# A change to a kernel

A Trainium2 kernel in raw Bass. Each change is traced through the code before it is run; then its result is given, and at the end why.

## The inputs

The reference program's inputs, by name, type and shape:

~~~text
dense_ctx: float32 [1024, 16]
ids: int32 [1024, 32]
tbl_0: float32 [12500, 16]
tbl_1: float32 [1250, 16]
tbl_2: float32 [12500, 16]
tbl_3: float32 [125000, 16]
tbl_4: float32 [12500, 16]
tbl_5: float32 [1250, 16]
tbl_6: float32 [1250, 16]
tbl_7: float32 [1000, 16]
tbl_8: float32 [1000, 16]
tbl_9: float32 [1250, 16]
tbl_10: float32 [12500, 16]
tbl_11: float32 [12500, 16]
tbl_12: float32 [125000, 16]
tbl_13: float32 [125000, 16]
tbl_14: float32 [1250, 16]
tbl_15: float32 [12500, 16]
tbl_16: float32 [12500, 16]
tbl_17: float32 [125000, 16]
tbl_18: float32 [1250, 16]
tbl_19: float32 [1000, 16]
tbl_20: float32 [1000, 16]
tbl_21: float32 [125000, 16]
tbl_22: float32 [125000, 16]
tbl_23: float32 [125000, 16]
tbl_24: float32 [125000, 16]
tbl_25: float32 [1000, 16]
tbl_26: float32 [12500, 16]
tbl_27: float32 [125000, 16]
tbl_28: float32 [12500, 16]
tbl_29: float32 [1250, 16]
tbl_30: float32 [125000, 16]
tbl_31: float32 [1000, 16]
W_top1: float32 [208, 512]
b_top1: float32 [512]
W_top2: float32 [512, 256]
b_top2: float32 [256]
W_top3: float32 [256, 1]
L0_rec_W0: float32 [32, 32, 64]
L0_rec_W1: float32 [32, 64, 64]
L0_rec_W2: float32 [32, 64, 64]
~~~

## The kernel

This version passes the check below.

~~~python
from contextlib import ExitStack
import concourse.bass as bass
from concourse import mybir
F32 = mybir.dt.float32
F32R = mybir.dt.float32r
I32 = mybir.dt.int32
ALU = mybir.AluOpType
ACT = mybir.ActivationFunctionType
AX_X = mybir.AxisListType.X
P = 128
BATCH = 1024
FIELDS = 32
DIM = 16
MAPS = 64
DENSE = 16
HID1, HID2 = 512, 256
ROWS = [12500, 1250, 12500, 125000, 12500, 1250, 1250, 1000, 1000, 1250, 12500, 12500, 125000, 125000, 1250,
        12500, 12500, 125000, 1250, 1000, 1000, 125000, 125000, 125000, 125000, 1000, 12500, 125000, 12500,
        1250, 125000, 1000]
COLS = BATCH * DIM
HALF = 512
PAIR = 2 * HALF
STEPS = COLS // PAIR
STEP_B = BATCH // STEPS
HALF_B = STEP_B // 2
QUART = P // FIELDS
GATHERS = STEP_B // QUART
GROUP = 2
TILES = FIELDS * MAPS // P
POOL_TILES = 3
POOL_RANGES = {1: [13, 14, 15], 2: [13, 14, 15, 12]}
POOL_STEP = len(POOL_RANGES[1]) + len(POOL_RANGES[2])
GROUP_TILES = {1: [range(0, 2), range(2, 4), range(4, 6), range(6, 8), range(8, 10), range(10, 12), range(12, 13)],
               2: [range(0, 2), range(2, 4), range(4, 6), range(6, 8), range(8, 10), range(10, 11), range(11, 12)]}
GROUPS = len(GROUP_TILES[1])
LOADS = GROUP_TILES[1]
TWICE = 4
TWICE_GROUPS = TWICE // GROUP
SHIFT_TILES = 4
SHIFT_GROUPS = SHIFT_TILES // GROUP
SHIFT_RANGES = [range(GROUP * g, GROUP * (g + 1)) for g in range(SHIFT_GROUPS)]
LOW_BEFORE = 3
SHIFT_AT = [0, 1, 2, 3, 8, 9, 10, 11]
FIRST_SHIFT_AT = list(range(5, 13))
SHIFTS_EARLY = 4
X0_BEFORE = 2
POOL_BEFORE = 2
EARLY_GATHERS = 11
FIRST_BANKS = 4
BANKS = 2 * SHIFT_TILES
RING = 4
PER_STEP = 2 * GROUPS + SHIFT_GROUPS
X0_LOADS = 16 * QUART
MLP = ([(1, 0, j) for j in range(HID1 // P)] + [(2, 0, j) for j in range(HID2 // P)] +
       [(1, 1, j) for j in range(HID1 // P)] + [(3, 0, 0)] + [(2, 1, j) for j in range(HID2 // P)] + [(3, 1, 0)])
MLP_EARLY = HID1 // P
MLP_BANKS = 4
def first(s):
    return isinstance(s, int) and s == 0
def cin_tower_kernel(nc, table, ids, id_offset, dense_t, w0_a, w0_b, w0_sq, w1, w2, shifts,
                     wt1_a, wt1_b, bt1, wt2, bt2, wt3, x0_rows, x0_parts, out):
    with ExitStack() as ctx:
        def sb(name, shape, dt=F32):
            return ctx.enter_context(nc.sbuf_tensor(name, shape, dt))
        def bank(name):
            return ctx.enter_context(nc.psum_tensor(name, [P, HALF], F32))
        def sem(name):
            return ctx.enter_context(nc.semaphore(name))
        ids_sb = sb("ids_sb", [P, BATCH // QUART], I32)
        off_sb = sb("off_sb", [P, GATHERS], I32)
        row_first = sb("row_first", [P, 3, GATHERS], I32)
        row_sb = sb("row_sb", [P, 2, GATHERS], I32)
        emb = sb("emb", [P, 2, GATHERS * DIM])
        emb_hi = sb("emb_hi", [P, 2, GATHERS * DIM], F32R)
        emb_lo = sb("emb_lo", [P, 2, GATHERS * DIM], F32R)
        shifts_sb = sb("shifts_sb", [2 * FIELDS, SHIFT_TILES, P], F32R)
        x0hl = sb("x0hl", [2 * FIELDS, PAIR], F32R)
        w0s_sb = sb("w0s_sb", [P, SHIFT_TILES, MAPS])
        wsq_sb = sb("wsq_sb", [P, MAPS])
        w1_sb = sb("w1_sb", [P, TILES, MAPS])
        w2_sb = sb("w2_sb", [P, TILES, MAPS])
        x0x4 = sb("x0x4", [P, PAIR])
        x0sh = sb("x0sh", [P, SHIFT_TILES, PAIR])
        x0bc = sb("x0bc", [P, TILES + TWICE + POOL_TILES, PAIR])
        prod = sb("prod", [P, RING, GROUP, PAIR])
        squares = sb("squares", [P, PAIR])
        pool_prod = sb("pool_prod", [P, len(POOL_RANGES[2]), PAIR])
        shifts_in = pool_prod[0:2 * FIELDS, 0, 0:SHIFT_TILES * P].rearrange("p (t c) -> p t c", c=P)
        w0a_sb = pool_prod[:, 1, 0:SHIFT_TILES * MAPS].rearrange("p (t k) -> p t k", k=MAPS)
        w0b_sb = pool_prod[:, 1, SHIFT_TILES * MAPS:2 * SHIFT_TILES * MAPS].rearrange("p (t k) -> p t k", k=MAPS)
        wsq_in = pool_prod[:, 2, 0:MAPS]
        x1_sb = sb("x1_sb", [P, 2, HALF])
        x2_sb = sb("x2_sb", [P, 2, HALF])
        relu = sb("relu", [P, 3, HALF])
        z = sb("z", [P, 3, STEPS * HALF_B])
        zt_a = x0bc[:, 3, :]
        zt_b = x0bc[0:MAPS + DENSE, 0, :]
        wt1a_sb = x0bc[:, 1, 0:HID1]
        wt1b_sb = x0bc[0:MAPS + DENSE, 1, HID1:2 * HID1]
        wt2_sb = x0bc[:, 2, :].rearrange("p (k n) -> p k n", n=HID2)
        wt3_sb = sb("wt3_sb", [P, HID2 // P])
        bt1_sb = sb("bt1_sb", [P, HID1 // P])
        bt2_sb = sb("bt2_sb", [P, HID2 // P])
        h1 = x0bc[:, 13:15, :].rearrange("p a (b n) -> p (a b) n", b=2)
        h2 = x0bc[:, 15:16, :].rearrange("p a (b n) -> p (a b) n", b=2)
        y_sb = x0bc[96:97, 0, :]
        y0_ps, y1_ps, y2_ps = bank("y0_ps"), bank("y1_ps"), bank("y2_ps")
        shift_ps = bank("shift_ps")
        x1_ps = ctx.enter_context(nc.psum_tensor("x1_ps", [P, 2, HALF], F32))
        x2_ps = ctx.enter_context(nc.psum_tensor("x2_ps", [P, 2, HALF], F32))
        mlp_ps = [y0_ps[:], shift_ps[:], x1_ps[:, 0, :], x1_ps[:, 1, :]]
        ids_in = sem("ids_in")
        weights_in = sem("weights_in")
        mlp_in = sem("mlp_in")
        gathered = [sem(f"gathered{i}") for i in range(2)]
        scratch_out = [sem(f"scratch_out{i}") for i in range(2)]
        x0_in = sem("x0_in")
        x0hl_in = sem("x0hl_in")
        high_done = sem("high_done")
        low_done = sem("low_done")
        shifted = sem("shifted")
        shift_copied = sem("shift_copied")
        bc_in = [sem(f"bc_in{g}") for g in range(GROUPS)]
        bc_pool_in = sem("bc_pool_in")
        w0_ready = sem("w0_ready")
        products = sem("products")
        products_used = sem("products_used")
        pool_products = sem("pool_products")
        pool_products_used = sem("pool_products_used")
        x0_placed = sem("x0_placed")
        squared = sem("squared")
        squares_used = sem("squares_used")
        relu_done = [sem(f"relu{l}_done") for l in range(3)]
        spread_done = [sem(f"spread{l}_done") for l in range(2)]
        copied = [sem(f"copied{l}") for l in range(2)]
        summed = [sem(f"summed{l}") for l in range(3)]
        zt_ready = sem("zt_ready")
        mlp_mm = sem("mlp_mm")
        mlp_act = sem("mlp_act")
        stored = sem("stored")
        def layer0_end(s):
            return SHIFT_GROUPS if first(s) else s * PER_STEP - (GROUPS - SHIFT_GROUPS)
        def layer1_end(s):
            return PER_STEP * s + SHIFT_GROUPS + GROUPS
        def layer2_end(s, last=False):
            return PER_STEP * s + SHIFT_GROUPS + PER_STEP - (SHIFT_GROUPS if last else 0)
        def pool_end(s, l):
            return POOL_STEP * s + (POOL_STEP if l == 2 else len(POOL_RANGES[1]))
        def place(turn, t):
            if turn == 1 and t < TWICE:
                return TILES + t
            if turn == 1 and t >= TILES - POOL_TILES:
                return t + TWICE + POOL_TILES
            return t
        assert PER_STEP % RING == 0
        def slot0(s):
            return 0 if first(s) else (SHIFT_GROUPS + GROUPS) % RING
        SLOT1 = SHIFT_GROUPS % RING
        def slot2(last=False):
            return (SHIFT_GROUPS + GROUPS + (0 if last else SHIFT_GROUPS)) % RING
        def shift_bank(s, k):
            return [shift_ps[:], y1_ps[:], y2_ps[:], x2_ps[:, 0, :]][k % FIRST_BANKS] if first(s) else shift_ps[:]
        block = ctx.enter_context(nc.Block())
        def cols(s):
            return bass.ds(s * PAIR, PAIR)
        @block.sync
        def _(sp):
            sp.dma_start(ids_sb[:], ids).then_inc(ids_in, 16)
            sp.dma_start(off_sb[:], id_offset).then_inc(ids_in, 16)
            for dst, src in ((w0a_sb, w0_a), (w0b_sb, w0_b), (wsq_in, w0_sq), (w1_sb[:], w1), (w2_sb[:], w2),
                             (shifts_in, shifts)):
                sp.dma_start(dst, src).then_inc(weights_in, 16)
            def store_scratch(s, turn):
                sp.wait_ge(low_done, s + 1)
                for rows, part in ((x0_rows[:, cols(s)], emb[:]), (x0_parts[0:FIELDS, cols(s)], emb_hi[:]),
                                   (x0_parts[FIELDS:2 * FIELDS, cols(s)], emb_lo[:])):
                    sp.dma_start(rows.rearrange("f (q c) -> f q c", q=QUART),
                                 part.bitcast(F32)[:, turn, :]).then_inc(scratch_out[turn], 16)
            def load_parts(s, turn, n):
                if not first(s):
                    sp.wait_ge(shifted, s * BANKS)
                sp.wait_ge(scratch_out[turn], n * 48)
                sp.dma_start(x0hl[:].bitcast(F32), x0_parts[:, cols(s)]).then_inc(x0hl_in, 16)
            def load_x0(s):
                for g in range(QUART):
                    sp.dma_start(x0x4[FIELDS * g:FIELDS * (g + 1), :], x0_rows[:, cols(s)]).then_inc(x0_in, 16)
            def load_broadcast(s, turn, tiles, arrived):
                view = x0_rows[:, cols(s)].rearrange("(t h) c -> h t c", h=2)
                a, b = tiles[0], tiles[-1] + 1
                to = place(turn, a)
                for h in range(2):
                    sp.dma_start(x0bc[MAPS * h:MAPS * (h + 1), to:to + b - a, :],
                                 view[h, a:b].unsqueeze(0).to_broadcast([MAPS, b - a, PAIR])).then_inc(arrived, 16)
            def step(s, turn, n=None):
                if not first(s):
                    sp.wait_ge(products, layer2_end(s - 1))
                for g in range(TWICE_GROUPS):
                    load_broadcast(s + 1, 1 - turn, LOADS[g], bc_in[g])
                if not first(s):
                    sp.wait_ge(pool_products, pool_end(s - 1, 2))
                load_broadcast(s + 1, 1 - turn, range(TILES - POOL_TILES, TILES), bc_pool_in)
                if n is not None and not first(s):
                    store_scratch(s + 2, turn)
                    load_parts(s + 2, turn, n)
                for g in range(TWICE_GROUPS, GROUPS):
                    if g == X0_BEFORE and n is not None and not first(s):
                        sp.wait_ge(products_used, layer0_end(s + 1))
                        load_x0(s + 2)
                    if g < GROUPS - 1:
                        after = max(k for k in range(GROUPS) if set(GROUP_TILES[2][k]) & set(LOADS[g]))
                        sp.wait_ge(products, layer2_end(s) - GROUPS + after + 1)
                    else:
                        sp.wait_ge(pool_products, pool_end(s, 2))
                    load_broadcast(s + 1, 1 - turn, LOADS[g], bc_in[g])
                if first(s):
                    store_scratch(2, 0)
                    load_parts(2, 0, n)
                    sp.wait_ge(products_used, layer0_end(1))
                    load_x0(2)
            store_scratch(0, 0)
            load_parts(0, 0, 1)
            load_x0(0)
            for g in range(GROUPS):
                if g == 3:
                    sp.wait_ge(gathered[1], 16 * GATHERS)
                load_broadcast(0, 0, LOADS[g], bc_in[g])
                if g == 0:
                    load_broadcast(0, 0, range(TILES - POOL_TILES, TILES), bc_pool_in)
                if g == 3:
                    store_scratch(1, 1)
                if g == 4:
                    load_parts(1, 1, 1)
            sp.wait_ge(products_used, layer0_end(0))
            load_x0(1)
            step(0, 0, 2)
            with sp.Fori(0, (STEPS - 4) // 2) as i:
                step(i * 2 + 1, 1, i + 2)
                step(i * 2 + 2, 0, i + 3)
            step(STEPS - 3, 1, STEPS // 2)
            step(STEPS - 2, 0)
            sp.wait_ge(products, layer2_end(STEPS - 2))
            for dst, src in ((wt1a_sb, wt1_a), (wt1b_sb, wt1_b), (wt2_sb, wt2), (wt3_sb[:], wt3),
                             (bt1_sb[:], bt1), (bt2_sb[:], bt2), (zt_b[MAPS:, :], dense_t)):
                sp.dma_start(dst, src).then_inc(mlp_in, 16)
            sp.wait_ge(mlp_act, len(MLP))
            sp.dma_start(out.rearrange("b o -> o b"), y_sb).then_inc(stored, 16)
            sp.wait_ge(stored, 16)
        @block.gpsimd
        def _(pool):
            pool.wait_ge(ids_in, 32)
            def rows(s, turn, n):
                pool.wait_ge(scratch_out[turn], n * 48)
                pool.tensor_tensor(row_sb[:, turn, :], ids_sb[:, bass.ds(s * GATHERS, GATHERS)], off_sb[:], ALU.add)
                pool.drain()
            def gather(turn, row, part):
                for n in range(GATHERS)[part]:
                    pool.indirect_dma_start(emb[:, turn, DIM * n:DIM * (n + 1)], None, table,
                                            bass.IndirectOffsetOnAxis(row[:, n:n + 1], 0)
                                            ).then_inc(gathered[turn], 16)
            def layer(s, turn, l, x):
                pool.wait_ge(copied[l - 1], 4 * (s + 1))
                if l == 1:
                    pool.wait_ge(bc_pool_in, 32 * (s + 1))
                if not (first(s) and l == 1):
                    pool.wait_ge(pool_products_used, pool_end(s, 1) if l == 2 else pool_end(s - 1, 2))
                for k, t in enumerate(POOL_RANGES[l]):
                    pool.tensor_tensor(pool_prod[:, k], x0bc[:, place(turn, t), :],
                                       x[:].rearrange("p h c -> p (h c)"), ALU.mult).then_inc(pool_products, 1)
            def step(s, turn, n=None):
                layer(s, turn, 1, x1_sb)
                row = row_sb[:, 1 - turn]
                if first(s):
                    pool.wait_ge(scratch_out[0], 48)
                    gather(0, row_first[:, 2], slice(None))
                elif n is not None:
                    rows(s + 3, 1 - turn, n)
                    gather(1 - turn, row, slice(0, EARLY_GATHERS))
                layer(s, turn, 2, x2_sb)
                if first(s):
                    rows(3, 1, n)
                    gather(1, row, slice(None))
                elif n is not None:
                    gather(1 - turn, row, slice(EARLY_GATHERS, None))
            pool.tensor_tensor(row_first[:], ids_sb[:, 0:3 * GATHERS].rearrange("p (s n) -> p s n", s=3),
                               off_sb[:].unsqueeze(1).to_broadcast([P, 3, GATHERS]), ALU.add)
            pool.drain()
            gather(0, row_first[:, 0], slice(None))
            gather(1, row_first[:, 1], slice(None))
            pool.wait_ge(w0_ready, 4)
            step(0, 0, 1)
            with pool.Fori(0, (STEPS - 4) // 2) as i:
                step(i * 2 + 1, 1, i + 2)
                step(i * 2 + 2, 0, i + 2)
            for s in range(STEPS - 3, STEPS):
                step(s, s % 2)
        @block.vector
        def _(dve):
            dve.wait_ge(weights_in, 16 * 6)
            dve.tensor_tensor(w0s_sb[:], w0a_sb, w0b_sb, ALU.add).then_inc(w0_ready, 1)
            dve.tensor_scalar(wsq_sb[:], wsq_in, 1.0 / QUART, None, ALU.mult).then_inc(w0_ready, 1)
            dve.wait_ge(w0_ready, 1)
            own = slice(P - FIELDS, P)
            dve.tensor_copy(w0s_sb[own, SHIFT_TILES - 1, :], w0a_sb[own, SHIFT_TILES - 1, :]).then_inc(w0_ready, 1)
            def product(end, slot, count, left, right, fresh=False):
                if not fresh:
                    dve.wait_ge(products_used, end - RING)
                right = right[:].rearrange("p h c -> p (h c)").unsqueeze(1).to_broadcast([P, count, PAIR])
                dve.tensor_tensor(prod[:, slot, 0:count, :], left, right, ALU.mult).then_inc(products, 1)
            def low(s, turn, n):
                dve.wait_ge(high_done, s + 1)
                if not (isinstance(n, int) and n == 1):
                    dve.wait_ge(scratch_out[turn], (n - 1) * 48)
                dve.tensor_tensor(emb_lo[:, turn, :], emb[:, turn, :], emb_hi[:, turn, :].bitcast(F32),
                                  ALU.subtract).then_inc(low_done, 1)
            def layer0(s):
                dve.wait_ge(x0_placed, s + 1)
                for g in range(SHIFT_GROUPS):
                    dve.wait_ge(shift_copied, BANKS * s + 2 * GROUP * (g + 1))
                    end = layer0_end(s) - SHIFT_GROUPS + g + 1
                    product(end, (slot0(s) + g) % RING, GROUP, x0sh[:, GROUP * g:GROUP * (g + 1), :], x1_ps, first(s))
            def layer(s, turn, l, x, slot, end, low_of=None, low_before=LOW_BEFORE):
                dve.wait_ge(spread_done[l - 1], 4 * (s + 1))
                for g in range(GROUPS):
                    if low_of is not None and g == low_before:
                        low(*low_of)
                    if l == 1:
                        dve.wait_ge(bc_in[g], 32 * (s + 1))
                    at, count = place(turn, GROUP_TILES[l][g][0]), len(GROUP_TILES[l][g])
                    product(end - GROUPS + g + 1, (slot + g) % RING, count, x0bc[:, at:at + count, :], x,
                            first(s) and l == 1 and SHIFT_GROUPS + g < RING)
            def sums(s, l):
                dve.wait_ge(relu_done[l], s + 1)
                dve.tensor_reduce(z[:, l, bass.ds(s * HALF_B, HALF_B)],
                                  relu[:, l, :].rearrange("p (b d) -> p b d", d=DIM), AX_X,
                                  ALU.add).then_inc(summed[l], 1)
            def mlp_input(c):
                steps = STEPS // 2
                for l in range(3):
                    dve.wait_ge(summed[l], steps * (c + 1))
                for l, dst in enumerate((zt_a[0:MAPS, :], zt_a[MAPS:P, :], zt_b[0:MAPS, :])):
                    dst = dst[:, HALF * c:HALF * (c + 1)].rearrange("p (s h b) -> p s h b", h=2, b=HALF_B)
                    for h in range(2):
                        src = z[MAPS * h:MAPS * (h + 1), l, steps * HALF_B * c:steps * HALF_B * (c + 1)]
                        dve.tensor_copy(dst[:, :, h, :],
                                        src.rearrange("p (s b) -> p s b", b=HALF_B)).then_inc(zt_ready, 1)
            def step(s, turn, n=None, last=False):
                low_of = None if n is None else (s + 2, turn, n)
                if first(s):
                    layer(0, 0, 1, x1_ps, SLOT1, layer1_end(0), (1, 1, 1), 1)
                else:
                    layer(s, turn, 1, x1_ps, SLOT1, layer1_end(s), low_of)
                sums(s, 0)
                if not first(s):
                    sums(s - 1, 2)
                if last:
                    mlp_input(0)
                else:
                    layer0(s + 1)
                layer(s, turn, 2, x2_ps, slot2(last), layer2_end(s, last), low_of if first(s) else None)
                sums(s, 1)
            dve.tensor_copy(shifts_sb[:], shifts_in).then_inc(w0_ready, 1)
            low(0, 0, 1)
            layer0(0)
            step(0, 0, 2)
            with dve.Fori(0, (STEPS - 4) // 2) as i:
                step(i * 2 + 1, 1, i + 2)
                step(i * 2 + 2, 0, i + 3)
            step(STEPS - 3, 1, STEPS // 2)
            step(STEPS - 2, 0)
            step(STEPS - 1, 1, last=True)
            sums(STEPS - 1, 2)
            mlp_input(1)
        @block.scalar
        def _(act):
            def high(s, turn, n):
                act.wait_ge(gathered[turn], n * 16 * GATHERS)
                if not (isinstance(n, int) and n == 1):
                    act.wait_ge(scratch_out[turn], (n - 1) * 48)
                act.activation(emb_hi[:, turn, :], emb[:, turn, :], ACT.Copy).then_inc(high_done, 1)
            def copy_shifts(s, part=slice(None)):
                for k in range(BANKS)[part]:
                    act.wait_ge(shifted, BANKS * s + k + 1)
                    act.activation(x0sh[:, k // 2, HALF * (k % 2):HALF * (k % 2 + 1)], shift_bank(s, k),
                                   ACT.Copy).then_inc(shift_copied, 1)
            def square(s):
                act.wait_ge(x0_in, X0_LOADS * (s + 1))
                if not first(s):
                    act.wait_ge(squares_used, s)
                act.activation(squares[:], x0x4[:], ACT.Square).then_inc(squared, 1)
            def place_x0(s):
                act.wait_ge(x0_in, X0_LOADS * (s + 1))
                if not first(s):
                    act.wait_ge(products, layer1_end(s - 1))
                act.activation(x1_ps[:].rearrange("p h c -> p (h c)"), x0x4[:], ACT.Copy).then_inc(x0_placed, 1)
            def finish(s, l, ps, x=None, x_sb=None):
                if x is not None:
                    for to, done in ((x, spread_done[l]), (x_sb, copied[l])):
                        for h in range(2):
                            for copy in range(2):
                                act.activation(to[MAPS * copy:MAPS * (copy + 1), h, :],
                                               ps[MAPS * h:MAPS * (h + 1), :], ACT.Relu).then_inc(done, 1)
                if not first(s):
                    act.wait_ge(summed[l], s)
                act.activation(relu[:, l, :], ps[:], ACT.Relu).then_inc(relu_done[l], 1)
            def mlp(jobs):
                for n in jobs:
                    layer, c, j = MLP[n]
                    act.wait_ge(mlp_mm, n + 1)
                    ps = mlp_ps[n % MLP_BANKS]
                    if layer == 1:
                        act.activation(h1[:, j, :], ps, ACT.Relu, bias=bt1_sb[:, j:j + 1]).then_inc(mlp_act, 1)
                    elif layer == 2:
                        act.activation(h2[:, j, :], ps, ACT.Relu, bias=bt2_sb[:, j:j + 1]).then_inc(mlp_act, 1)
                    else:
                        act.activation(y_sb[:, HALF * c:HALF * (c + 1)], ps[0:1, :], ACT.Copy).then_inc(mlp_act, 1)
            def step(s, turn=None, n=None, last=False):
                if turn is not None and not first(s):
                    high(s + 2, turn, n)
                if isinstance(s, int) and s < 2:
                    copy_shifts(s + 1)
                if not last:
                    square(s + 1)
                    place_x0(s + 1)
                act.wait_ge(products_used, layer1_end(s))
                finish(s, 1, y1_ps, x2_ps, x2_sb)
                if not last:
                    act.wait_ge(products_used, layer0_end(s + 1))
                    if turn is not None and not first(s):
                        copy_shifts(s + 2, slice(0, SHIFTS_EARLY))
                    finish(s + 1, 0, y0_ps, x1_ps, x1_sb)
                if first(s):
                    high(2, turn, n)
                elif turn is not None:
                    copy_shifts(s + 2, slice(SHIFTS_EARLY, None))
                if last:
                    mlp(range(MLP_EARLY))
                act.wait_ge(products_used, layer2_end(s, last))
                finish(s, 2, y2_ps)
            high(0, 0, 1)
            copy_shifts(0, slice(0, BANKS // 2))
            place_x0(0)
            square(0)
            copy_shifts(0, slice(BANKS // 2, None))
            act.wait_ge(products_used, layer0_end(0))
            finish(0, 0, y0_ps, x1_ps, x1_sb)
            high(1, 1, 1)
            step(0, 0, 2)
            step(1, 1, 2)
            with act.Fori(1, (STEPS - 2) // 2) as i:
                step(i * 2, 0, i + 2)
                step(i * 2 + 1, 1, i + 2)
            step(STEPS - 2)
            step(STEPS - 1, last=True)
            mlp(range(MLP_EARLY, len(MLP)))
        @block.tensor
        def _(pe):
            def contract(ps, w, moving, first, final):
                for h in range(2):
                    last = pe.matmul(ps[MAPS * h:MAPS * (h + 1), :], w, moving[:, HALF * h:HALF * (h + 1)],
                                     start=first, stop=final)
                return last
            def shift(s, k):
                if k == 0:
                    pe.wait_ge(x0hl_in, 16 * (s + 1))
                if not first(s):
                    pe.wait_ge(shift_copied, BANKS * s + k)
                elif k >= FIRST_BANKS:
                    pe.wait_ge(shift_copied, k - FIRST_BANKS + 1)
                pe.matmul(shift_bank(s, k), shifts_sb[:, k // 2, :], x0hl[:, HALF * (k % 2):HALF * (k % 2 + 1)],
                          start=True, stop=True).then_inc(shifted, 1)
            def groups(end, slot, tiles, ps, w, start, pool_end=None, pool_tiles=(), shifts_of=None, shift_at=()):
                for g, group in enumerate(tiles):
                    k = g - POOL_BEFORE
                    if 0 <= k < len(pool_tiles):
                        pe.wait_ge(pool_products, pool_end - len(pool_tiles) + k + 1)
                        contract(ps, w[:, pool_tiles[k], :], pool_prod[:, k, :], False,
                                 False).then_inc(pool_products_used, 1)
                    pe.wait_ge(products, end - len(tiles) + g + 1)
                    for t in group:
                        if shifts_of is not None and t in shift_at:
                            shift(shifts_of, shift_at.index(t))
                        last = contract(ps, w[:, t, :], prod[:, (slot + g) % RING, t - group[0], :],
                                        start and t == 0, g == len(tiles) - 1 and t == group[-1])
                    last.then_inc(products_used, 1)
            def layer0(s):
                if not first(s):
                    pe.wait_ge(relu_done[0], s)
                pe.wait_ge(squared, s + 1)
                contract(y0_ps, wsq_sb[:], squares[:], True, False).then_inc(squares_used, 1)
                groups(layer0_end(s), slot0(s), SHIFT_RANGES, y0_ps, w0s_sb, False)
            def layer(s, l, ps, w, slot, end, shifts_of=None):
                if not first(s):
                    pe.wait_ge(relu_done[l], s)
                groups(end, slot, GROUP_TILES[l], ps, w, True, pool_end(s, l), POOL_RANGES[l], shifts_of,
                       FIRST_SHIFT_AT if l == 1 else SHIFT_AT)
            def mlp(jobs):
                for n in jobs:
                    layer, c, j = MLP[n]
                    ps = mlp_ps[n % MLP_BANKS]
                    if n >= MLP_BANKS:
                        pe.wait_ge(mlp_act, n - MLP_BANKS + 1)
                    if layer == 1:
                        b = slice(HALF * c, HALF * (c + 1))
                        out_f = slice(P * j, P * (j + 1))
                        pe.wait_ge(zt_ready, 6 * (c + 1))
                        pe.matmul(ps, wt1a_sb[:, out_f], zt_a[:, b], start=True, stop=False)
                        pe.matmul(ps, wt1b_sb[:, out_f], zt_b[:, b], start=False, stop=True).then_inc(mlp_mm, 1)
                        continue
                    pe.wait_ge(mlp_act, max(i for i in range(n) if MLP[i][:2] == (layer - 1, c)) + 1)
                    w, x, ks, rows = ((wt2_sb[:, :, P * j:P * (j + 1)], h1, HID1 // P, P) if layer == 2 else
                                      (wt3_sb[:].unsqueeze(2), h2, HID2 // P, 1))
                    for k in range(ks):
                        last = pe.matmul(ps[0:rows, :], w[:, k, :], x[:, k, :], start=k == 0, stop=k == ks - 1)
                    last.then_inc(mlp_mm, 1)
            def step(s, more=True, last=False):
                layer(s, 1, y1_ps, w1_sb, SLOT1, layer1_end(s), s + 1 if isinstance(s, int) and s < 2 else None)
                if last:
                    pe.wait_ge(mlp_in, 16 * 7)
                    pe.wait_ge(relu_done[0], STEPS)
                    mlp(range(MLP_EARLY))
                else:
                    layer0(s + 1)
                layer(s, 2, y2_ps, w2_sb, slot2(last), layer2_end(s, last),
                      s + 2 if more and not first(s) else None)
            pe.wait_ge(w0_ready, 4)
            pe.wait_ge(weights_in, 16 * 6)
            for k in range(BANKS):
                shift(0, k)
            layer0(0)
            step(0)
            step(1)
            with pe.Fori(2, STEPS - 2) as s:
                step(s)
            step(STEPS - 2, more=False)
            step(STEPS - 1, more=False, last=True)
            mlp(range(MLP_EARLY, len(MLP)))
def kernel(**inputs):
    import numpy as np
    import concourse.bacc as bacc
    from concourse.bass_utils import run_bass_kernel_spmd
    get = {k: np.asarray(v) for k, v in inputs.items()}
    w0 = get["L0_rec_W0"]
    m = np.arange(FIELDS)
    shift = QUART * np.arange(SHIFT_TILES)[None, None, :] + np.arange(QUART)[:, None, None] + 1
    other = (m[None, :, None] + shift) % FIELDS
    own = np.broadcast_to(m[None, :, None], other.shape)
    pick = other.reshape(P, SHIFT_TILES).T[None] == m[:, None, None]
    offsets = np.concatenate([[0], np.cumsum(ROWS)[:-1]]).astype(np.int32)
    def rows_of(w):
        return w.reshape(TILES, P, MAPS).transpose(1, 0, 2)
    arrays = {
        "table": np.concatenate([get[f"tbl_{f}"] for f in range(FIELDS)], axis=0),
        "ids": get["ids"].T.reshape(FIELDS, STEPS, QUART, GATHERS).transpose(0, 2, 1, 3).reshape(P, -1),
        "id_offset": np.repeat(offsets, QUART)[:, None].repeat(GATHERS, axis=1),
        "dense_t": get["dense_ctx"].T,
        "w0_a": w0[own, other].reshape(P, SHIFT_TILES, MAPS),
        "w0_b": w0[other, own].reshape(P, SHIFT_TILES, MAPS),
        "w0_sq": np.tile(w0[m, m], (QUART, 1)),
        "w1": rows_of(get["L0_rec_W1"]),
        "w2": rows_of(get["L0_rec_W2"]),
        "shifts": np.tile(pick.astype(np.float32), (2, 1, 1)),
        "wt1_a": get["W_top1"][0:P],
        "wt1_b": get["W_top1"][P:],
        "bt1": get["b_top1"].reshape(HID1 // P, P).T,
        "wt2": get["W_top2"].reshape(HID1 // P, P, HID2).transpose(1, 0, 2),
        "bt2": get["b_top2"].reshape(HID2 // P, P).T,
        "wt3": get["W_top3"].reshape(HID2 // P, P).T,
    }
    arrays = {k: np.ascontiguousarray(a) for k, a in arrays.items()}
    nc = bacc.Bacc("TRN2", target_bir_lowering=False, num_devices=1)
    args = [nc.dram_tensor(k, a.shape, mybir.dt.from_np(a.dtype), kind="ExternalInput").ap()
            for k, a in arrays.items()]
    x0_rows = nc.dram_tensor("x0_rows", [FIELDS, COLS], F32, kind="Internal").ap()
    x0_parts = nc.dram_tensor("x0_parts", [2 * FIELDS, COLS], F32, kind="Internal").ap()
    out = nc.dram_tensor("out", [BATCH, 1], F32, kind="ExternalOutput").ap()
    cin_tower_kernel(nc, *args, x0_rows, x0_parts, out)
    r = run_bass_kernel_spmd(nc, [arrays], core_ids=[0])
    return r.results[0]["out"]
~~~

## The check

Each version is built for the chip and then run in the instruction-level simulator with its race detector on. The run must end, and the outputs must be finite and agree with the reference within bounds. A version can fail by a data race, a semaphore race, a deadlock, NaN or inf, wrong values, a read of memory that it has not written, or a refusal by the build. The simulator fills memory that was never written with NaN and refuses most reads of bytes that still belong to an earlier tile. The race detector takes semaphore waits and drains, with what follows from them, as order. Queue order serves between TensorE's matmuls and transposes, except in the row-tile case below; on another engine it does not order a compute instruction's write after an earlier compute instruction's read, whatever the distance. It also counts as data races, when nothing orders them, two engines on one PSUM bank and 32-partition quadrant, reads included; two matmuls from different row tiles of one tiling mode into one bank and quadrant; and two Pool instructions in which different Q7 cores both read or both write the same 16 partitions, the cores being counted from each operand's start partition. A wait on an engine's compute instruction covers its earlier compute instructions. Most reads of SBUF or PSUM bytes last written under another tensor's name are refused, padding included.

## Change 1, to the kernel above

~~~diff
--- before.py
+++ after.py
@@ -39,13 +39,16 @@
 SHIFT_TILES = 4
 SHIFT_GROUPS = SHIFT_TILES // GROUP
 SHIFT_RANGES = [range(GROUP * g, GROUP * (g + 1)) for g in range(SHIFT_GROUPS)]
-LOW_BEFORE = 3
+LATE = 2
+LOW_BEFORE = 5
+LATE_LOW_BEFORE = 3
 SHIFT_AT = [0, 1, 2, 3, 8, 9, 10, 11]
-FIRST_SHIFT_AT = list(range(5, 13))
+FIRST_SHIFT_AT = [range(5, 13), range(2, 10)]
 SHIFTS_EARLY = 4
 X0_BEFORE = 2
 POOL_BEFORE = 2
 EARLY_GATHERS = 11
+FIRST_GATHERS = [(16, 0), (20, 6), (12, 7), (12, 7)]
 FIRST_BANKS = 4
 BANKS = 2 * SHIFT_TILES
 RING = 4
@@ -55,8 +58,11 @@
        [(1, 1, j) for j in range(HID1 // P)] + [(3, 0, 0)] + [(2, 1, j) for j in range(HID2 // P)] + [(3, 1, 0)])
 MLP_EARLY = HID1 // P
 MLP_BANKS = 4
+FIRST_ROWS = 3
 def first(s):
     return isinstance(s, int) and s == 0
+def late(s):
+    return isinstance(s, int) and s < LATE
 def cin_tower_kernel(nc, table, ids, id_offset, dense_t, w0_a, w0_b, w0_sq, w1, w2, shifts,
                      wt1_a, wt1_b, bt1, wt2, bt2, wt3, x0_rows, x0_parts, out):
     with ExitStack() as ctx:
@@ -68,7 +74,7 @@
             return ctx.enter_context(nc.semaphore(name))
         ids_sb = sb("ids_sb", [P, BATCH // QUART], I32)
         off_sb = sb("off_sb", [P, GATHERS], I32)
-        row_first = sb("row_first", [P, 3, GATHERS], I32)
+        row_first = sb("row_first", [P, FIRST_ROWS, GATHERS], I32)
         row_sb = sb("row_sb", [P, 2, GATHERS], I32)
         emb = sb("emb", [P, 2, GATHERS * DIM])
         emb_hi = sb("emb_hi", [P, 2, GATHERS * DIM], F32R)
@@ -199,11 +205,11 @@
                 if not first(s):
                     sp.wait_ge(pool_products, pool_end(s - 1, 2))
                 load_broadcast(s + 1, 1 - turn, range(TILES - POOL_TILES, TILES), bc_pool_in)
-                if n is not None and not first(s):
+                if n is not None and not late(s):
                     store_scratch(s + 2, turn)
                     load_parts(s + 2, turn, n)
                 for g in range(TWICE_GROUPS, GROUPS):
-                    if g == X0_BEFORE and n is not None and not first(s):
+                    if g == X0_BEFORE and n is not None and not late(s):
                         sp.wait_ge(products_used, layer0_end(s + 1))
                         load_x0(s + 2)
                     if g < GROUPS - 1:
@@ -212,11 +218,11 @@
                     else:
                         sp.wait_ge(pool_products, pool_end(s, 2))
                     load_broadcast(s + 1, 1 - turn, LOADS[g], bc_in[g])
-                if first(s):
-                    store_scratch(2, 0)
-                    load_parts(2, 0, n)
-                    sp.wait_ge(products_used, layer0_end(1))
-                    load_x0(2)
+                if late(s):
+                    store_scratch(s + 2, turn)
+                    load_parts(s + 2, turn, n)
+                    sp.wait_ge(products_used, layer0_end(s + 1))
+                    load_x0(s + 2)
             store_scratch(0, 0)
             load_parts(0, 0, 1)
             load_x0(0)
@@ -233,10 +239,10 @@
             sp.wait_ge(products_used, layer0_end(0))
             load_x0(1)
             step(0, 0, 2)
-            with sp.Fori(0, (STEPS - 4) // 2) as i:
+            step(1, 1, 2)
+            with sp.Fori(1, STEPS // 2 - 1) as i:
+                step(i * 2, 0, i + 2)
                 step(i * 2 + 1, 1, i + 2)
-                step(i * 2 + 2, 0, i + 3)
-            step(STEPS - 3, 1, STEPS // 2)
             step(STEPS - 2, 0)
             sp.wait_ge(products, layer2_end(STEPS - 2))
             for dst, src in ((wt1a_sb, wt1_a), (wt1b_sb, wt1_b), (wt2_sb, wt2), (wt3_sb[:], wt3),
@@ -266,33 +272,40 @@
                 for k, t in enumerate(POOL_RANGES[l]):
                     pool.tensor_tensor(pool_prod[:, k], x0bc[:, place(turn, t), :],
                                        x[:].rearrange("p h c -> p (h c)"), ALU.mult).then_inc(pool_products, 1)
-            def step(s, turn, n=None):
+            def first_gathers(a, b):
+                for k in range(a, b):
+                    s, n = divmod(k, GATHERS)
+                    if s >= FIRST_ROWS and n == 0:
+                        rows(s, s % 2, s // 2)
+                    elif s == 2 and n == 0:
+                        pool.wait_ge(scratch_out[0], 48)
+                    gather(s % 2, row_first[:, s] if s < FIRST_ROWS else row_sb[:, s % 2], slice(n, n + 1))
+            def step(s, turn, n):
+                row = row_sb[:, 1 - turn]
                 layer(s, turn, 1, x1_sb)
-                row = row_sb[:, 1 - turn]
-                if first(s):
-                    pool.wait_ge(scratch_out[0], 48)
-                    gather(0, row_first[:, 2], slice(None))
-                elif n is not None:
-                    rows(s + 3, 1 - turn, n)
-                    gather(1 - turn, row, slice(0, EARLY_GATHERS))
+                rows(s + 3, 1 - turn, n)
+                gather(1 - turn, row, slice(0, EARLY_GATHERS))
                 layer(s, turn, 2, x2_sb)
-                if first(s):
-                    rows(3, 1, n)
-                    gather(1, row, slice(None))
-                elif n is not None:
-                    gather(1 - turn, row, slice(EARLY_GATHERS, None))
-            pool.tensor_tensor(row_first[:], ids_sb[:, 0:3 * GATHERS].rearrange("p (s n) -> p s n", s=3),
-                               off_sb[:].unsqueeze(1).to_broadcast([P, 3, GATHERS]), ALU.add)
+                gather(1 - turn, row, slice(EARLY_GATHERS, None))
+            pool.tensor_tensor(row_first[:], ids_sb[:, 0:FIRST_ROWS * GATHERS].rearrange("p (s n) -> p s n", n=GATHERS),
+                               off_sb[:].unsqueeze(1).to_broadcast([P, FIRST_ROWS, GATHERS]), ALU.add)
             pool.drain()
-            gather(0, row_first[:, 0], slice(None))
-            gather(1, row_first[:, 1], slice(None))
+            done = 2 * GATHERS
+            first_gathers(0, done)
             pool.wait_ge(w0_ready, 4)
-            step(0, 0, 1)
-            with pool.Fori(0, (STEPS - 4) // 2) as i:
+            for s, counts in enumerate(FIRST_GATHERS):
+                for l, x in ((1, x1_sb), (2, x2_sb)):
+                    layer(s, s % 2, l, x)
+                    first_gathers(done, done + counts[l - 1])
+                    done += counts[l - 1]
+            assert done == (len(FIRST_GATHERS) + 3) * GATHERS
+            with pool.Fori(len(FIRST_GATHERS) // 2, STEPS // 2 - 2) as i:
+                step(i * 2, 0, i + 1)
                 step(i * 2 + 1, 1, i + 2)
-                step(i * 2 + 2, 0, i + 2)
+            step(STEPS - 4, 0, STEPS // 2 - 1)
             for s in range(STEPS - 3, STEPS):
-                step(s, s % 2)
+                layer(s, s % 2, 1, x1_sb)
+                layer(s, s % 2, 2, x2_sb)
         @block.vector
         def _(dve):
             dve.wait_ge(weights_in, 16 * 6)
@@ -348,7 +361,7 @@
                 if first(s):
                     layer(0, 0, 1, x1_ps, SLOT1, layer1_end(0), (1, 1, 1), 1)
                 else:
-                    layer(s, turn, 1, x1_ps, SLOT1, layer1_end(s), low_of)
+                    layer(s, turn, 1, x1_ps, SLOT1, layer1_end(s), None if late(s) else low_of)
                 sums(s, 0)
                 if not first(s):
                     sums(s - 1, 2)
@@ -356,16 +369,17 @@
                     mlp_input(0)
                 else:
                     layer0(s + 1)
-                layer(s, turn, 2, x2_ps, slot2(last), layer2_end(s, last), low_of if first(s) else None)
+                layer(s, turn, 2, x2_ps, slot2(last), layer2_end(s, last),
+                      low_of if late(s) else None, LATE_LOW_BEFORE)
                 sums(s, 1)
             dve.tensor_copy(shifts_sb[:], shifts_in).then_inc(w0_ready, 1)
             low(0, 0, 1)
             layer0(0)
             step(0, 0, 2)
-            with dve.Fori(0, (STEPS - 4) // 2) as i:
+            step(1, 1, 2)
+            with dve.Fori(1, STEPS // 2 - 1) as i:
+                step(i * 2, 0, i + 2)
                 step(i * 2 + 1, 1, i + 2)
-                step(i * 2 + 2, 0, i + 3)
-            step(STEPS - 3, 1, STEPS // 2)
             step(STEPS - 2, 0)
             step(STEPS - 1, 1, last=True)
             sums(STEPS - 1, 2)
@@ -414,10 +428,10 @@
                     else:
                         act.activation(y_sb[:, HALF * c:HALF * (c + 1)], ps[0:1, :], ACT.Copy).then_inc(mlp_act, 1)
             def step(s, turn=None, n=None, last=False):
-                if turn is not None and not first(s):
+                if isinstance(s, int) and s <= LATE:
+                    copy_shifts(s + 1)
+                if turn is not None and not late(s):
                     high(s + 2, turn, n)
-                if isinstance(s, int) and s < 2:
-                    copy_shifts(s + 1)
                 if not last:
                     square(s + 1)
                     place_x0(s + 1)
@@ -425,11 +439,11 @@
                 finish(s, 1, y1_ps, x2_ps, x2_sb)
                 if not last:
                     act.wait_ge(products_used, layer0_end(s + 1))
-                    if turn is not None and not first(s):
+                    if turn is not None and not late(s):
                         copy_shifts(s + 2, slice(0, SHIFTS_EARLY))
                     finish(s + 1, 0, y0_ps, x1_ps, x1_sb)
-                if first(s):
-                    high(2, turn, n)
+                if late(s):
+                    high(s + 2, turn, n)
                 elif turn is not None:
                     copy_shifts(s + 2, slice(SHIFTS_EARLY, None))
                 if last:
@@ -444,9 +458,9 @@
             act.wait_ge(products_used, layer0_end(0))
             finish(0, 0, y0_ps, x1_ps, x1_sb)
             high(1, 1, 1)
-            step(0, 0, 2)
-            step(1, 1, 2)
-            with act.Fori(1, (STEPS - 2) // 2) as i:
+            for s in range(4):
+                step(s, s % 2, s // 2 + 2)
+            with act.Fori(2, STEPS // 2 - 1) as i:
                 step(i * 2, 0, i + 2)
                 step(i * 2 + 1, 1, i + 2)
             step(STEPS - 2)
@@ -492,7 +506,7 @@
                 if not first(s):
                     pe.wait_ge(relu_done[l], s)
                 groups(end, slot, GROUP_TILES[l], ps, w, True, pool_end(s, l), POOL_RANGES[l], shifts_of,
-                       FIRST_SHIFT_AT if l == 1 else SHIFT_AT)
+                       FIRST_SHIFT_AT[0 if first(s) else 1] if l == 1 else SHIFT_AT)
             def mlp(jobs):
                 for n in jobs:
                     layer, c, j = MLP[n]
@@ -513,7 +527,7 @@
                         last = pe.matmul(ps[0:rows, :], w[:, k, :], x[:, k, :], start=k == 0, stop=k == ks - 1)
                     last.then_inc(mlp_mm, 1)
             def step(s, more=True, last=False):
-                layer(s, 1, y1_ps, w1_sb, SLOT1, layer1_end(s), s + 1 if isinstance(s, int) and s < 2 else None)
+                layer(s, 1, y1_ps, w1_sb, SLOT1, layer1_end(s), s + 1 if isinstance(s, int) and s <= LATE else None)
                 if last:
                     pe.wait_ge(mlp_in, 16 * 7)
                     pe.wait_ge(relu_done[0], STEPS)
@@ -521,15 +535,15 @@
                 else:
                     layer0(s + 1)
                 layer(s, 2, y2_ps, w2_sb, slot2(last), layer2_end(s, last),
-                      s + 2 if more and not first(s) else None)
+                      s + 2 if more and not late(s) else None)
             pe.wait_ge(w0_ready, 4)
             pe.wait_ge(weights_in, 16 * 6)
             for k in range(BANKS):
                 shift(0, k)
             layer0(0)
-            step(0)
-            step(1)
-            with pe.Fori(2, STEPS - 2) as s:
+            for s in range(LATE + 1):
+                step(s)
+            with pe.Fori(LATE + 1, STEPS - 2) as s:
                 step(s)
             step(STEPS - 2, more=False)
             step(STEPS - 1, more=False, last=True)
~~~

### Trace

1. Hunks in order.
 - Constants: `LATE = 2`, `LOW_BEFORE` 3→5, `LATE_LOW_BEFORE = 3`, two `FIRST_SHIFT_AT` ranges, `FIRST_GATHERS`, `FIRST_ROWS`, `late(s)`.
 - `row_first`: same size, named constant.
 - SP: for steps 0 and 1, `store_scratch(s+2)`, `load_parts(s+2)`, `load_x0(s+2)` move to the step's end; step 1 is unrolled, the loop covers 2..13.
 - Pool: gathers of batches 2..6 spread over steps 0..3; loop 4..11, then 12, then bare layers 13..15.
 - DVE: `low(3)` moves to layer 2 of step 1; the others sit before group 5; loop 2..13.
 - ACT: `copy_shifts(s+1)` for s≤2 comes before `high`; `high(3)` moves late; four steps unrolled.
 - PE: steps 0..2 shift s+1 in layer 1; layer 2 shifts s+2 from step 2; loop 3..13.
 Constants: STEPS=16, GATHERS=16, PER_STEP=16, BANKS=8.

2. Is each batch shifted once, in order? PE: batch 0 up front; steps 0, 1, 2 in layer 1 give 1, 2, 3; step 2 layer 2 gives 4; loop 3..13 gives 5..15; step 14 has `more=False`. ACT: `copy_shifts` 0, then 1, 2, 3 at the starts of steps 0..2, then 4 inside step 2 (0..3, 4..7), up to 15 in step 13. `range(2, 10)` lies within tiles 0..12 of layer 1, so all eight shifts are emitted. The counts agree.

3. Gather counts. 16+0+20+6+12+7+12+7 = 80, from `done` = 32 to 112 = (4+3)*16, so the assertion holds. Batch 2 is k 32..47 (step 0 after layer 1); batch 3 is 48..63 and batch 4's first four are 64..67 (step 1 after layer 1); 68..73 after layer 2; 74..79, then batch 5's 80..85 (step 2 after layer 1); 86..92; 93..95, then 96..104 (step 3); 105..111. The loop i=2..5 runs steps 4..11: step 4 gathers batch 7 with n=3, step 5 batch 8 with n=4, step 11 batch 14 with n=7; step 12 gathers batch 15 with n=7. Every n equals batch//2, the number of earlier stores of that turn.

4. Can a gather overwrite `emb` or `row_sb` in use? `rows(3,1,1)` waits for `scratch_out[1]` 48, `rows(4,0,2)` for 96 on turn 0, `rows(5,1,2)` for 96 on turn 1, `rows(6,0,3)` for 144. Each store comes after `low_done`, which follows `high`, which waited for the full `gathered` count. So batch 5's write of `row_sb[:,1]` follows batch 3's finished offset reads, and the store's reads of `emb` have ended. Batch 4 has no earlier reader of `row_sb[:,0]`, since batch 2 used `row_first[:, 2]`. Batch 2 has its own wait for 48. `pool.drain()` in `rows` puts the index write before the DMA. The Trainium skill's DMA page requires the completion semaphore for such a dependency, and here it is always the full count: no later batch of a turn is issued before the previous one's `high` has passed.

5. Does anything read scratch before it is stored? Broadcasts of batch 2 are in SP step 1; `load_parts(2, 0, 2)` at the end of step 0 waits for `scratch_out[0]` ≥ 96. Batch 3 is broadcast in step 2, after `load_parts(3, 1, 2)` waited for 96 on turn 1. `load_x0` always follows `load_parts`. From step 2 the old placement holds: step 2 has n=3 for batch 4, step 13 has n=8 for batch 15. SP carries these waits itself, so the later DMAs are ordered.

6. `x0hl`: `load_parts(2)` waits for `shifted` 16, `load_parts(3)` for 24 (shift 2, PE step 1 layer 1), `load_parts(4)` for 32 (shift 3, PE step 2 layer 1). Each covers every reader of the previous contents.

7. Is `x0sh` overwritten while layer 0 reads it? `copy_shifts(2)` now starts at tile 2, earlier than tile 5. PE passes `pe.wait_ge(products, end - len(tiles) + g + 1)` with g=1 of step 1's layer 1 before `shift(2,0)`; those products come after DVE's `layer0(1)`, and the wait covers earlier DVE instructions. ACT's `shifted` wait inherits that. Batch 3 in step 2 is alike. Bank `shift_ps`: `shift(2,k)` waits for `shift_copied` 16+k, so no PE write meets an ACT read.

8. Deadlock in step 1? PE stalls at tile 2 until `x0hl_in` 48. SP's tail of step 0 needs step 0 products, `pool_end(0,2)` and `low(2)`; `low(2)` needs `high(2)`, which needs batch 2, gathered after Pool's first layer. None needs PE's step 1. DVE in step 1's layer 1 has no `low`, so `layer1_end(1)` products are reached, `place_x0(2)` passes, `layer0(2)` runs, then `finish(2,0)` and `high(3)`. Batch 3 was issued after Pool's layer 1 and waits only for store 1. Pool then waits at `rows(4)` for store 2, from SP step 0's tail, and goes on to layer 2.

9. Deadlock in step 2, the tightest place? ACT does `copy_shifts(3)` before `high(4)`; DVE does `low(4)` before group 5. If shift 3 needed a product after `low(4)`, there would be a cycle. Shifts sit at tiles 2..9, and groups 1..4 end at tile 9; DVE issues groups 0..4 first. Group 4 needs group 0 used (`end - RING`), and group 0 holds no shift. PE's Pool contractions at g=2,3,4 need `layer(2,1)`, whose earlier gathers 68..73 carry no `rows` wait. `x0hl_in` 64 comes from SP step 1's tail, which needs products and Pool layer 2 of step 1, `low(3)` and `layer0_end(2)`=27 used. So the cycle does not form.

10. Then `high(4)` needs batch 4, whose last gathers 74..79 precede `rows(5)`'s wait. SP step 2 stores 4 after `low(4)`, and PE's `shift(4,0)` at tile 0 of layer 2 waits for `x0hl_in` 80, all ahead of it. `rows(6)` in Pool step 3 waits for store 4, made in SP step 2. `high(5)` in ACT step 3 needs 93..95, issued after Pool's layer (3,1), which needs `finish(3,0)` of ACT step 2. `high(6)` in step 4 needs Pool's step 3 to end, which needs only `finish(3,1)`.

11. `x0x4`: `load_x0(3)` waits for `layer0_end(2)`; that implies `x0_placed` ≥ 3, whose increment follows `square(2)` on ACT. `emb_hi`: `high(3)` waits for `scratch_out[1]` 48, `high(4)` for `scratch_out[0]` 96. `low` waits match. ACT's i=2..6 gives `high(6,0,4)` to `high(15,1,8)`.

12. Operands are of the former kinds: same dtypes, starting partitions and shapes; `rearrange` with n=16 gives three rows. Tail steps 14 and 15 keep `n` None on DVE and `turn` None on ACT, and SP's last step, 14, keeps `n` None, so no extra store or copy occurs.

13. No fault was found. The riskiest new arrangement is `copy_shifts(3)` before `high(4)` against `low(4)` in step 2; `LOW_BEFORE = 5` with `range(2, 10)` closes it, since every shift lies in groups issued before that `low`. The forecast is that the version passes.

Verdict before the run: it passes the check (chance of passing: 90 in 100).

### Result

The version passed the check.

## Why change 1 passed

A near version deadlocked:

~~~text
DeadlockException: Deadlock detected!
simulate(): machine quiescent with 8 timeline(s) still parked — deadlock:
  Core 0: DVE waits for ACT, ACT waits for PE, PE waits for DVE.
  The program has branches, so an instruction said to be still to come may never run.
  Core 0: DVE is stuck at I-3077 (FusedRegOps, just before kernel.py:326): high_done (Sem109) is 4 and must be >= 5. ACT I-1803 (Activation, kernel.py:393) would add 1, but comes 4 instructions after I-1796, where ACT is stuck; 3 more instructions would add to it.
[cut]
~~~

From that version to this one:

~~~diff
--- before.py
+++ after.py
@@ -44,5 +44,5 @@
 LATE_LOW_BEFORE = 3
 SHIFT_AT = [0, 1, 2, 3, 8, 9, 10, 11]
-FIRST_SHIFT_AT = list(range(5, 13))
+FIRST_SHIFT_AT = [range(5, 13), range(2, 10)]
 SHIFTS_EARLY = 4
 X0_BEFORE = 2
@@ -507,5 +507,5 @@
                     pe.wait_ge(relu_done[l], s)
                 groups(end, slot, GROUP_TILES[l], ps, w, True, pool_end(s, l), POOL_RANGES[l], shifts_of,
-                       FIRST_SHIFT_AT if l == 1 else SHIFT_AT)
+                       FIRST_SHIFT_AT[0 if first(s) else 1] if l == 1 else SHIFT_AT)
             def mlp(jobs):
                 for n in jobs:
~~~

The riskiest place is the first layer of step 2. ACT runs `copy_shifts(s + 1)` before `high(s + 2, turn, n)`, so all eight shifts of batch 3 must finish before `high(4)`. DVE runs `low(4)` before group 5, and its `dve.wait_ge(high_done, s + 1)` needs 5. The code's rule is therefore that no shift of batch 3 may wait for a product that DVE issues after that `low`.

`range(2, 10)` meets it: tiles 2 to 9 lie in groups 1 to 4, and DVE issues groups 0 to 4 first. For its ring slot group 4 needs only group 0 used, and group 0 holds no shift.

The near version put the shifts at tiles 5 to 12. Tiles 10 and 11 are group 5 and tile 12 is group 6, so shifts 5, 6 and 7 stood behind `pe.wait_ge(products, ...)` for products that follow `low(4)`. The message shows this cycle: DVE is stuck with `high_done` 4, needing 5, ACT's Activation I-1803 comes after the point where it is stuck, and ACT waits for PE, PE for DVE. ACT's exact stop is likely the copy of shift 5; the message does not name its wait. Step 0 may keep `range(5, 13)`: its layer 1 runs only `low(1)`, whose `high(1)` precedes `copy_shifts(1)` on ACT.

The trace in hindsight. Step 9 decided it, and step 13 named the same place. Step 1 is false in "the others sit before group 5": `low(0)` comes before any layer, `low(1)` before group 1 and `low(2)` before group 3. Step 1 is also false in saying that SP's stores and loads move for step 0: they already stood at that step's end, and only those of step 1 move. Where step 9 says that `x0hl_in` 64 needs "`layer0_end(2)`=27 used", SP's own wait for that count follows `load_parts(3, 1, 2)` and guards `load_x0(3)`; the need comes through the waits for products before the tail. Step 10 is false in "needs only `finish(3,1)`": Pool's step 3 also waits in `rows(6)` for `scratch_out[0]` at 144, and in layer 2 for `pool_products_used`. None changes the outcome. The pass settles the ordering doubts of steps 4 to 11 in the simulator; a chip was not run.

To carry over. When one engine's queue is reordered so that a batch of copies precedes the activation another engine awaits, map each copy's source matmul to its product group and check that all those groups are issued before that await.
